# Transformer decoder: causal, cross and latent attention with expert feed-forward layers

A Trainium2 kernel in raw Bass, and a series of changes to it. Each change is traced through the code, then its result is given.

The kernel keeps 1024 tokens of width 128 in SBUF and passes them through a series of blocks, each holding at most one program per engine, ordered by semaphores. `project_small_heads` splits queries and keys into three bf16 parts and sends them to DRAM. `attend_small_heads` loads six part products per head into Kst and Qst, where row ROW of each 64-row half carries ones on the key side and the negated maximum on the query side. The PE scores and weighs, the scalar engine evacuates and negates, the vector engine takes maxima and normalises, and gpsimd stages Vst and clears buffers. PSUM banks 5 to 7 are handed round in one fixed order of items, guarded by `wait_place`.

## The inputs

The reference program's inputs, by name, type and shape:

~~~text
x: float32 [1, 1024, 128]
ctx_768: float32 [1, 6404, 96]
L0_attn_w_q: float32 [128, 128]
L0_attn_w_k: float32 [128, 128]
L0_attn_w_v: float32 [128, 128]
L0_attn_w_o: float32 [128, 128]
L0_xattn_wq: float32 [128, 128]
L0_xattn_bq: float32 [128]
L0_xattn_wk: float32 [96, 128]
L0_xattn_bk: float32 [128]
L0_xattn_wv: float32 [96, 128]
L0_xattn_bv: float32 [128]
L0_xattn_wo: float32 [128, 128]
L0_xattn_bo: float32 [128]
L0_ffn_rw1: float32 [128, 512]
L0_ffn_rb1: float32 [512]
L0_ffn_rw2: float32 [512, 8]
L0_ffn_rb2: float32 [8]
L0_ffn_W1: float32 [8, 128, 512]
L0_ffn_b1: float32 [8, 512]
L0_ffn_W2: float32 [8, 512, 128]
L0_ffn_b2: float32 [8, 128]
L1_attn_Wq: float32 [128, 128]
L1_attn_bq: float32 [128]
L1_attn_Wdown: float32 [128, 32]
L1_attn_bdown: float32 [32]
L1_attn_Wup: float32 [32, 256]
L1_attn_bup: float32 [256]
L1_attn_Wout: float32 [128, 128]
L1_attn_bout: float32 [128]
L1_xattn_w_q: float32 [128, 1024]
L1_xattn_w_kv: float32 [96, 2048]
L1_xattn_w_out: float32 [1024, 128]
L1_xattn_b_out: float32 [128]
L1_ffn_Wg: float32 [128, 8]
L1_ffn_bg: float32 [8]
L1_ffn_W1: float32 [8, 128, 512]
L1_ffn_W2: float32 [8, 512, 128]
L1_ffn_W3: float32 [8, 128, 512]
~~~

## The kernel

This version passes the check below. Parts that the changes do not touch are left out, as marked.

~~~python
from contextlib import ExitStack
import numpy as np
import concourse.bass as bass
from concourse import mybir
from concourse.alu_op_type import AluOpType as ALU
F32, BF16, F32R = mybir.dt.float32, mybir.dt.bfloat16, mybir.dt.float32r
ACT = mybir.ActivationFunctionType
AX = mybir.AxisListType.X
P = 128
T, D = 1024, 128
TT = T // P
HALF = 512
HALVES = T // HALF
HEADS, DH = 16, D // 16
NCTX, DC = 6404, 96
KT = -(-NCTX // P)
NPAD = KT * P
LAST_ROWS = NCTX - (KT - 1) * P
EPS = 1e-5
MASKED = -1e30
GROUP = 4
GROUPS = HEADS // GROUP
PARTS = 3
PRODUCTS = ((0, 0), (0, 1), (1, 0), (1, 1), (0, 2), (2, 0))
ROWS = (0, 8, 16, 24, 40, 48)
ROW = 32
DH2 = 64
FF, FC, EXPERTS = 512, 4, 8
LATENT = 32
class Mem:
# ... lines 31 to 37 left out
    def sb(self, name, shape, dtype=F32):
        return self.stack.enter_context(self.nc.sbuf_tensor(f"{self.prefix}_{name}", shape, dtype))
    def sem(self, name):
        self.sems.append(self.nc.alloc_semaphore(name=f"{self.prefix}_{name}"))
        return self.sems[-1]
# ... lines 43 to 49 left out
def flat(t):
    return t.rearrange("p a b -> p (a b)")
def layernorm(nc, name, x, xn, xnT, ident, PS):
    with ExitStack() as stack:
        m = Mem(nc, stack, name)
        stat = m.sb("stat", [P, TT])
        var = m.sb("var", [P, TT])
        rstd = m.sb("rstd", [P, TT])
        power = m.sb("power", [P, TT])
        square = m.sb("square", [P, TT, D])
        chain, power_set = m.sem("chain"), m.sem("power_set")
        var_ready, rstd_ready, xn_ready = m.sem("var_ready"), m.sem("rstd_ready"), m.sem("xn_ready")
        turned, copied = m.sem("turned"), m.sem("copied")
        block = stack.enter_context(nc.Block())
        @block.vector
        def _(dve):
            step = chained(dve, chain)
            step(dve.tensor_reduce(stat[:, :], x[:, :, :], AX, ALU.add))
            step(dve.tensor_scalar(stat[:, :], stat[:, :], 1.0 / D, None, ALU.mult))
            step(dve.tensor_tensor(xn[:, :, :], x[:, :, :], stat[:, :].unsqueeze(2).to_broadcast([P, TT, D]),
                                   ALU.subtract))
            step(dve.tensor_tensor(square[:, :, :], xn[:, :, :], xn[:, :, :], ALU.mult))
            step(dve.tensor_reduce(var[:, :], square[:, :, :], AX, ALU.add))
            dve.tensor_scalar(var[:, :], var[:, :], 1.0 / D, EPS, ALU.mult, ALU.add).then_inc(var_ready, 1)
            dve.wait_ge(rstd_ready, 1)
            dve.tensor_tensor(xn[:, :, :], xn[:, :, :], rstd[:, :].unsqueeze(2).to_broadcast([P, TT, D]),
                              ALU.mult).then_inc(xn_ready, 1)
            dve.wait_ge(turned, 1)
            dve.tensor_copy(xnT[:, 0:HALF], PS[:, 0, :]).then_inc(copied, 1)
        @block.gpsimd
        def _(pool):
            pool.memset(power[:, :], -0.5).then_inc(power_set, 1)
            pool.wait_ge(power_set, 1)
            pool.wait_ge(var_ready, 1)
            pool.tensor_tensor(rstd[:, :], var[:, :], power[:, :], ALU.pow).then_inc(rstd_ready, 1)
        @block.tensor
        def _(pe):
            pe.wait_ge(xn_ready, 1)
            for t in range(TT):
                i = pe.transpose(PS[:, t // 4, (t % 4) * P:(t % 4 + 1) * P], xn[:, t, :], ident[:, :])
                if t % 4 == 3:
                    i.then_inc(turned, 1)
        @block.scalar
        def _(act):
            act.wait_ge(turned, 2)
            act.activation(xnT[:, HALF:T], PS[:, 1, :], ACT.Copy).then_inc(copied, 1)
def project_small_heads(nc, name, m, PS, keysT, krows, nkeys, wk, wv, qsrcT, wq, bq, kparts, qparts, Vall,
                        spare=None):
    ntiles = -(-nkeys // P)
    RING = 3
    fills = [("q", f * HALF, HALF) for f in range(HALVES)]
    fills += [("k", c, min(HALF, ntiles * P - c)) for c in range(0, ntiles * P, HALF)]
    with ExitStack() as stack:
        s = Mem(nc, stack, name)
        rest = s.sb("rest", [P, 2, HALF])
        parts = s.sb("parts", [P, RING, PARTS, HALF], BF16)
        biased = s.sb("biased", [P, 2, HALF])
        filled, biased_ok, part1, rest1 = s.sem("filled"), s.sem("biased_ok"), s.sem("part1"), s.sem("rest1")
        part2, part3 = s.sem("part2"), s.sem("part3")
        out = [s.sem(f"out{b}") for b in range(RING)]
        v_filled, v_copied, ones_set = s.sem("v_filled"), s.sem("v_copied"), s.sem("ones_set")
        vbanks = -(-ntiles // 4)
        block = stack.enter_context(nc.Block())
        @block.tensor
        def _(pe):
            for n, (kind, c, w) in enumerate(fills):
                if n >= 2:
                    pe.wait_ge(rest1, n - 1)
                if kind == "q":
                    i = pe.matmul(PS[:, n % 2, 0:w], wq, qsrcT[0:P, c:c + w], start=True, stop=True)
                else:
                    i = pe.matmul(PS[:, n % 2, 0:w], wk, keysT[0:krows, c:c + w], start=True, stop=True)
                i.then_inc(filled, 1)
            for t in range(ntiles):
                b = t // 4
                if t % 4 == 0 and b >= 4:
                    pe.wait_ge(v_copied, b - 3)
                i = pe.matmul(PS[:, 4 + b % 4, (t % 4) * P:(t % 4 + 1) * P], keysT[0:krows, t * P:(t + 1) * P], wv,
                              start=True, stop=True)
                if t % 4 == 3 or t == ntiles - 1:
                    i.then_inc(v_filled, 1)
        @block.scalar
        def _(act):
            def second(n):
                w = fills[n][2]
                act.wait_ge(rest1, n + 1)
                act.activation(parts[:, n % RING, 1, 0:w], rest[:, n % 2, 0:w], ACT.Copy).then_inc(part2, 1)
            for n, (kind, c, w) in enumerate(fills):
                act.wait_ge(filled, n + 1)
                if n >= RING:
                    act.wait_ge(out[n % RING], 16 * PARTS * (n // RING))
                if kind == "q":
                    if n >= 2:
                        act.wait_ge(rest1, n - 1)
                    act.activation(biased[:, n % 2, 0:w], PS[:, n % 2, 0:w], ACT.Identity,
                                   bias=bq if bq is not None else 0.0).then_inc(biased_ok, 1)
                    act.wait_ge(biased_ok, n + 1)
                source = biased if kind == "q" else PS
                act.activation(parts[:, n % RING, 0, 0:w], source[:, n % 2, 0:w], ACT.Copy).then_inc(part1, 1)
                if n >= 1:
                    second(n - 1)
            second(len(fills) - 1)
        @block.vector
        def _(dve):
            def third(n):
                w = fills[n][2]
                dve.wait_ge(part2, n + 1)
                dve.tensor_tensor(parts[:, n % RING, 2, 0:w], rest[:, n % 2, 0:w], parts[:, n % RING, 1, 0:w],
                                  ALU.subtract).then_inc(part3, 1)
            for n, (kind, c, w) in enumerate(fills):
                dve.wait_ge(part1, n + 1)
                if n >= 2:
                    dve.wait_ge(part3, n - 1)
                source = biased if kind == "q" else PS
                dve.tensor_tensor(rest[:, n % 2, 0:w], source[:, n % 2, 0:w], parts[:, n % RING, 0, 0:w],
                                  ALU.subtract).then_inc(rest1, 1)
                if n >= 1:
                    third(n - 1)
            third(len(fills) - 1)
            for b in range(vbanks):
                k = min(4, ntiles - 4 * b)
                dve.wait_ge(v_filled, b + 1)
                dve.tensor_copy(Vall[:, 4 * b:4 * b + k, :, 0:DH],
                                PS[:, 4 + b % 4, 0:k * P].rearrange("p (t h d) -> p t h d", t=k, h=HEADS)
                                ).then_inc(v_copied, 1)
        @block.gpsimd
        def _(pool):
            pool.memset(Vall[:, 0:ntiles, :, DH:DH + 1], 1.0).then_inc(ones_set, 1)
            if nkeys % P:
                pool.wait_ge(ones_set, 1)
                pool.memset(Vall[:, ntiles - 1, :, DH:DH + 1], 0.0).then_inc(ones_set, 1)
                pool.wait_ge(ones_set, 2)
                pool.memset(Vall[0:nkeys % P, ntiles - 1, :, DH:DH + 1], 1.0).then_inc(ones_set, 1)
            if spare is not None:
                spare(pool)
        @block.sync
        def _(sp):
            for n, (kind, c, w) in enumerate(fills):
                sp.wait_ge(part3, n + 1)
                dst = qparts if kind == "q" else kparts
                for j in range(PARTS):
                    sp.dma_start(dst[j, :, c:c + w], parts[:, n % RING, j, 0:w]).then_inc(out[n % RING], 16)
            for b in range(RING):
                sp.wait_ge(out[b], 16 * PARTS * len(fills[b::RING]))
def attend_small_heads(nc, name, PS, ident, kparts, qparts, Vall, Kst, Qst, Vst, O, nkeys, masks, spare=None):
    scale = 1.0 / float(np.sqrt(DH))
    causal = masks is not None
    NT = -(-nkeys // P)
    NCH = -(-nkeys // HALF)
    PIECE = 4
    PIECES = -(-NCH // PIECE)
    UNITS = GROUPS * HALVES
    QT = HALF // P
    RING, PV, SIDE, BANKS = 3, 4, 5, 3
    AHEAD = 4 if causal else 10
    LOADS = 16 * 2 * len(PRODUCTS)
    def keys_of(n):
        return (n % HALVES + 1) * HALF if causal else nkeys
    def tiles_of(n):
        return -(-keys_of(n) // P)
    def items_of(n):
        items = []
        for c in range(-(-keys_of(n) // HALF)):
            for a in range(2):
                for qt in range(QT):
                    end = (n % HALVES * QT + qt + 1) * P if causal else nkeys
                    if c * HALF < end:
                        items.append(("m", n, c, a, qt, min(HALF, end - c * HALF)))
# ... lines 218 to 221 left out
    STEPS = base[UNITS]
# ... lines 223 to 247 left out
    assert [i for i in order if i[0] == "m"] == maxima
    place, freed, n_dve, n_neg = {}, [], 0, 0
    for item in order:
        place[item] = len(freed)
        if item[0] == "m":
            freed += [("dve", n_dve + 1), ("dve", n_dve + 2)]
            n_dve += 2
        elif item[0] == "o":
            freed.append(("dve", n_dve + 1))
            n_dve += 1
        else:
            freed.append(("neg", n_neg + 2))
            n_neg += 2
    maximum_number = {item: i for i, item in enumerate(maxima)}
    turn_number = {item: i for i, item in enumerate(i for i in order if i[0] == "t")}
    def bank(p):
        return SIDE + p % BANKS
    def cols(n):
        return slice(n % HALVES * HALF, (n % HALVES + 1) * HALF)
    PSf = PS[:, :, :].rearrange("p a b -> p (a b)")
    with ExitStack() as stack:
# ... lines 269 to 272 left out
        heads_out = m.sb("heads_out", [P, HALF])
        inv = m.sb("inv", [P, QT, GROUP])
        pieces_set, staged, row_cleared = m.sem("pieces_set"), m.sem("staged"), m.sem("row_cleared")
        first_loaded = [m.sem(f"first_loaded{i}") for i in range(PIECES)]
        k_loaded, q_loaded = [m.sem("k_loaded0"), m.sem("k_loaded1")], [m.sem("q_loaded0"), m.sem("q_loaded1")]
        max_scored, dve_freed, top_ready = m.sem("max_scored"), m.sem("dve_freed"), m.sem("top_ready")
        top_turned, negated = m.sem("top_turned"), m.sem("negated")
        scored, exped, pv_done = m.sem("scored"), m.sem("exped"), m.sem("pv_done")
        out_copied, out_turned, inverted = m.sem("out_copied"), m.sem("out_turned"), m.sem("inverted")
        block = stack.enter_context(nc.Block())
        @block.gpsimd
        def _(pool):
            for g in range(GROUPS):
                if g >= 1:
                    pool.wait_ge(pv_done, base[2 * g])
                pool.tensor_copy(Vst[:, :, :, 0:DH + 1],
                                 Vall[:, 0:NT, g * GROUP:(g + 1) * GROUP, :]).then_inc(staged, 1)
                if spare is not None:
                    pool.wait_ge(staged, g + 1)
                    spare(pool, g)
                if 2 <= g + 1 < GROUPS:
                    pool.wait_ge(scored, 2 * base[2 * g])
                    pool.wait_ge(staged, g + 1)
                    for s in range(2):
                        r = 64 * s + ROW
                        pool.memset(Qst[r:r + 1, (g + 1) % 2, :, :], 0.0).then_inc(row_cleared, 1)
                        pool.wait_ge(row_cleared, 2 * (g - 1) + s + 1)
        @block.sync
        def _(sp):
            def load(dst, src, g, at, part_of, done):
                for i, r in enumerate(ROWS):
                    heads = src[PRODUCTS[i][part_of], g * GROUP * DH:(g + 1) * GROUP * DH, at].rearrange(
                        "(a s d) n -> s d a n", s=2, d=DH)
                    for s in range(2):
                        sp.dma_start(dst[64 * s + r:64 * s + r + DH, g % 2, :, at], heads[s]).then_inc(done, 16)
            load(Qst, qparts, 0, slice(0, T), 1, q_loaded[0])
            for i, done in enumerate(first_loaded):
                load(Kst, kparts, 0, slice(i * PIECE * HALF, min(NT * P, (i + 1) * PIECE * HALF)), 0, done)
            for g in range(1, GROUPS):
                if g >= 2:
                    sp.wait_ge(scored, 2 * base[2 * (g - 1)])
                load(Qst, qparts, g, slice(0, T), 1, q_loaded[g % 2])
                load(Kst, kparts, g, slice(0, NT * P), 0, k_loaded[g % 2])
        @block.tensor
        def _(pe):
            def wait_place(p):
                if p >= BANKS:
                    who, count = freed[p - BANKS]
                    pe.wait_ge(dve_freed if who == "dve" else negated, count)
            def take(item):
                p, n = place[item], item[1]
                g = n // HALVES
                if item[0] == "m":
# ... lines 326 to 369 left out
            def score(j, a):
# ... lines 371 to 378 left out
                for s in range(2):
                    rows = slice(64 * s, 64 * s + 64)
                    i = pe.matmul(PS[:, 2 * (e % 2) + s, :], Kst[rows, g % 2, a, kt * P:(kt + 1) * P],
                                  Qst[rows, g % 2, a, cols(n)], start=True, stop=not masked, tile_position=(64 * s, 0))
                if masked:
                    identb, _, by_key = masks
# ... lines 385 to 388 left out
            def weigh(j):
# ... lines 390 to 392 left out
                if kt == 0:
                    if n >= 1:
                        pe.wait_ge(out_copied, n)
                    if n % HALVES == 0:
                        pe.wait_ge(staged, n // HALVES + 1)
                for k in range(GROUP):
                    i = pe.matmul(PS[32 * k:32 * k + 32, PV, :], Vst[:, kt, k, :], prob[:, j % RING, k, :],
                                  start=(kt == 0), stop=(kt == tiles_of(n) - 1), tile_position=(0, 32 * k))
                i.then_inc(pv_done, 1)
# ... lines 402 to 417 left out
        def _(act):
            def negate(item):
                n, a = item[1], item[2]
                act.wait_ge(top_turned, turn_number[item] + 1)
                for s in range(2):
                    r = 64 * s + ROW
                    act.activation(Qst[r:r + 1, n // HALVES % 2, a, cols(n)], PS[r:r + 1, bank(place[item]), :], ACT.Copy,
                                   scale=-1.0).then_inc(negated, 1)
            def copy_out(n):
# ... lines 427 to 449 left out
        @block.vector
        def _(dve):
            def take(item):
                p, n = place[item], item[1]
                if item[0] == "m":
                    c, a, qt, w = item[2:]
                    dve.wait_ge(max_scored, maximum_number[item] + 1)
                    for s in range(2):
                        k = (a * QT + qt) * 2 + s
                        dve.tensor_reduce(top_piece[:, n % 2, k, c:c + 1], PS[:, bank(p + s), 0:w], AX,
                                          ALU.max).then_inc(dve_freed, 1)
                    if maximum_number[item] + 1 == ends[n]:
                        dve.wait_ge(dve_freed, freed[p + 1][1])
                        dve.tensor_reduce(top[:, n % 2, :], top_piece[:, n % 2, :, :], AX, ALU.max
                                          ).then_inc(top_ready, 1)
                elif item[0] == "o":
                    g = n // HALVES
                    dve.wait_ge(out_turned, n + 1)
                    if n >= 1:
                        dve.wait_ge(dve_freed, freed[place[("o", n - 1)]][1])
                    turned = PS[:, bank(p), :].rearrange("p (t j c) -> p t j c", t=QT, j=GROUP)
                    dve.reciprocal(inv[:, :, :], turned[:, :, :, DH:DH + 1].rearrange("p t j c -> p t (j c)")
                                   ).then_inc(inverted, 1)
                    dve.wait_ge(inverted, n + 1)
                    out = O[:, n % HALVES * QT:(n % HALVES + 1) * QT, g * GROUP * DH:(g + 1) * GROUP * DH]
                    dve.tensor_tensor(out.rearrange("p t (j d) -> p t j d", d=DH), turned[:, :, :, 0:DH],
                                      inv[:, :, :].unsqueeze(3).to_broadcast([P, QT, GROUP, DH]),
                                      ALU.mult).then_inc(dve_freed, 1)
            dve.memset(top_piece[:, :, :, :], MASKED).then_inc(pieces_set, 1)
            dve.wait_ge(pieces_set, 1)
            for item in first:
                take(item)
            for j in range(STEPS):
                for item in plan[j]:
                    take(item)
            for item in last_items:
                take(item)
def project_out(nc, name, PS, O, x, w, bias_row, ones_row, ident):
    with ExitStack() as stack:
        m = Mem(nc, stack, name)
        OT = m.sb("OT", [P, T])
        turned, copied, summed, added = m.sem("turned"), m.sem("copied"), m.sem("summed"), m.sem("added")
        block = stack.enter_context(nc.Block())
        @block.tensor
        def _(pe):
            for t in range(TT):
                i = pe.transpose(PS[:, t // 4, (t % 4) * P:(t % 4 + 1) * P], O[:, t, :], ident[:, :])
                if t % 4 == 3:
                    i.then_inc(turned, 1)
            pe.wait_ge(copied, 2)
            for t in range(TT):
                at = PS[:, 2 + t // 4, (t % 4) * P:(t % 4 + 1) * P]
                i = pe.matmul(at, OT[:, t * P:(t + 1) * P], w, start=True, stop=bias_row is None)
                if bias_row is not None:
                    i = pe.matmul(at, ones_row, bias_row, start=False, stop=True)
            i.then_inc(summed, 1)
        @block.scalar
        def _(act):
            for b in range(2):
                act.wait_ge(turned, b + 1)
                act.activation(OT[:, b * HALF:(b + 1) * HALF], PS[:, b, :], ACT.Copy).then_inc(copied, 1)
        @block.vector
        def _(dve):
            dve.wait_ge(summed, 1)
            dve.tensor_tensor(flat(x[:, :, :]), flat(x[:, :, :]), flat(PS[:, 2:4, :]), ALU.add).then_inc(added, 1)
def attend_over_heads(nc, name, PS, xnT, O, A, ones_row):
    HQ = DH // 2
    of_pool = [n for n in range(2 * TT) if n % 3 != 2]
    SCORES_OF_POOL = len([n for n in of_pool if n < TT])
# ... lines 519 to 528 left out
    with ExitStack() as stack:
        m = Mem(nc, stack, name)
        wq, wdown = m.sb("wq", [P, D]), m.sb("wdown", [P, LATENT])
        wup, bq = m.sb("wup", [LATENT + 1, 2 * D]), m.sb("bq", [1, D])
        bdown, trig = m.sb("bdown", [LATENT, 1]), m.sb("trig", [P, 2, TT, HQ])
        latent = m.sb("latent", [LATENT + 1, T])
# ... lines 535 to 549 left out
        def _(sp):
            for dst, src in ((wq[:, :], A["mla_wq"]), (wdown[:, :], A["mla_wdown"]), (wup[:, :], A["mla_wup"]),
                             (bq[:, :], A["mla_bq"]), (bdown[:, :], A["mla_bdown"]), (trig[:, :, :, :], A["trig"])):
                sp.dma_start(dst, src).then_inc(loaded, 16)
        @block.tensor
        def _(pe):
            pe.wait_ge(loaded, 96)
            for hf in range(HALVES):
                i = pe.matmul(PS[0:LATENT, hf, :], wdown[:, :], xnT[:, hf * HALF:(hf + 1) * HALF],
                              start=True, stop=True)
            i.then_inc(lat_filled, 1)
            for t in range(TT):
                at = PS[:, 2 + t // 4, (t % 4) * P:(t % 4 + 1) * P]
                pe.matmul(at, xnT[:, t * P:(t + 1) * P], wq[:, :], start=True, stop=False)
                i = pe.matmul(at, ones_row, bq[:, :], start=False, stop=True)
            i.then_inc(filled, 1)
            pe.wait_ge(lat_ready, 1)
            pe.wait_ge(one_set, 1)
            for t in range(TT):
                i = pe.matmul(PS[:, 4 + t // 2, (t % 2) * 2 * D:(t % 2 + 1) * 2 * D], latent[:, t * P:(t + 1) * P],
                              wup[:, :], start=True, stop=True)
            i.then_inc(filled, 1)
        @block.scalar
        def _(act):
            act.wait_ge(lat_filled, 1)
            act.activation(latent[0:LATENT, :], flat(PS[0:LATENT, 0:2, :]), ACT.Identity,
                           bias=bdown[:, :]).then_inc(lat_ready, 1)
            act.wait_ge(filled, 1)
            act.activation(flat(raw_q[:, :, :]), flat(PS[:, 2:4, :]), ACT.Copy).then_inc(copied, 1)
            act.wait_ge(filled, 2)
            kv = PS[:, 4:8, :].rearrange("p b (u h c) -> p (b u) h c", u=2, h=HEADS)
            act.activation(raw_k[:, :, :, :], kv[:, :, :, 0:DH], ACT.Copy).then_inc(copied, 1)
            act.activation(v[:, :, :, :], kv[:, :, :, DH:2 * DH], ACT.Copy).then_inc(copied, 1)
            act.wait_ge(shifted, 1)
            a = att[:, :, :, :].rearrange("p t h g -> p (t h g)")
            act.activation(a, a, ACT.Exp, scale=1.0 / float(np.sqrt(DH))).then_inc(exped, 1)
# ... lines 586 to 596 left out
        def _(pool):
            pool.memset(latent[LATENT:LATENT + 1, :], 1.0).then_inc(one_set, 1)
            pool.wait_ge(copied, 2)
            pool.wait_ge(loaded, 96)
            rope(pool, chained(pool, pchain), k, raw_k, u1[:, :, :, :], u2[:, :, :, :], k_ready)
            pool.wait_ge(k_ready, 1)
            pool.wait_ge(q_ready, 1)
            for i, n in enumerate(of_pool):
                if i >= 2:
                    pool.wait_ge(reduced, i - 1)
                if i == SCORES_OF_POOL:
                    pool.wait_ge(divided, 1)
                product(pool, n, prod[:, i % 2, :], q, k, att, v).then_inc(multiplied, 1)
# ... lines 610 to 648 left out
def attend_wide_heads(nc, name, PS, ident, ctxT, xnT, x, O, A, ones_row):
    scale = DH2 ** -0.5
    KF = -(-NPAD // HALF)
    VF = -(-KT // 4)
    MF = -(-NCTX // HALF)
    PAIRS = HEADS // 2
    RING = 6
    QH = TT // HALVES
    PV, SIDE, BANKS = 4, 5, 3
# ... lines 658 to 665 left out
    MAX_AT = KT - 4
# ... lines 667 to 680 left out
    BY_ACT = ("v", "next v", "t")
    HI_COPIES = {"q": 2, "k": 1}
    def acts(order, n):
        return len([item for item in order[:n] if item[0] in BY_ACT])
# ... lines 685 to 688 left out
    NFIRST, NSIDE = len(first), len(orders[False])
    assert NSIDE % BANKS == 0
    AF, DF, CF = acts(first, NFIRST), dves(first, NFIRST), copies(first, NFIRST)
    NA, ND, NC = acts(orders[False], NSIDE), dves(orders[False], NSIDE), copies(orders[False], NSIDE)
# ... lines 693 to 709 left out
    with ExitStack() as stack:
# ... lines 711 to 760 left out
        def _(sp):
            def load_head(head, u):
                sp.dma_start(wk[:, u, :].unsqueeze(1), A["x1_wk"][:, head, :]).then_inc(w_loaded[u], 16)
                sp.dma_start(wq[:, u, :].unsqueeze(1), A["x1_wq"][:, head, :]).then_inc(w_loaded[u], 16)
            def load_out(head, u):
                sp.dma_start(wo[:, u, :].unsqueeze(1), A["x1_wo"][:, head, :]).then_inc(wo_loaded[u], 16)
            def load_values(cols, u):
                sp.dma_start(wv[:, u, :], A["x1_wv"][:, cols]).then_inc(wv_loaded[u], 16)
            sp.dma_start(bo[:, :], A["x1_bo"]).then_inc(bo_loaded, 16)
            for u in range(2):
                load_head(bass.ds(u, 1), u)
                load_out(bass.ds(u, 1), u)
                load_values(bass.ds(u * DH2, DH2), u)
            sp.wait_ge(side_filled, first.index(("k", KF - 1)) + 1)
            load_head(bass.ds(2, 1), 0)
            used = orders[False].index(("k", KF - 1)) + 1
            values_used = orders[False].index(("v", VF - 1)) + 1
            with sp.Fori(0, PAIRS - 1) as p:
                for u in range(2):
                    sp.wait_ge(side_filled, side_base(p * 2 + u) + max(used, values_used))
                    load_head(bass.ds(2 * p + (u + 3), 1), 1 - u)
                    load_out(bass.ds(2 * p + (u + 2), 1), u)
                    load_values(bass.ds((2 * p + (u + 2)) * DH2, DH2), u)
            sp.wait_ge(side_filled, side_base(HEADS - 2) + (orders[False].index(finish[-1]) + 1))
            load_out(bass.ds(HEADS, 1), 0)
            sp.wait_ge(w_loaded[0], 32 * (PAIRS + 1))
        @block.tensor
        def _(pe):
            def side(item, i, v, act0, dve0, copy0, order):
                bank = bank_of(i if order is not first else i - NFIRST)
                before = i - BANKS
                if before >= 0:
                    if order[before][0] in BY_ACT:
                        pe.wait_ge(act_freed, act0 + acts(order, before + 1))
                    else:
                        pe.wait_ge(dve_freed, dve0 + dves(order, before + 1))
                elif order is not first:
                    whole = orders[False]
                    if whole[before][0] in BY_ACT:
                        pe.wait_ge(act_freed, act0 - (NA - acts(whole, NSIDE + before + 1)))
                    else:
                        pe.wait_ge(dve_freed, dve0 - (ND - dves(whole, NSIDE + before + 1)))
                if item[0] == "s":
                    for t in range(QH):
# ... lines 805 to 824 left out
                elif item[0] == "m":
# ... lines 826 to 828 left out
                    if qt == 0:
                        pe.wait_ge(hi_copied, copy0 + copies(order, order.index(("k", f)) + 1))
                        if f == 0:
                            pe.wait_ge(dve_freed, dve0 + dves(order, order.index(("q", HALVES - 1)) + 1))
                    ins = pe.matmul(PS[:, bank, 0:w], qA[:, v, qt * P:(qt + 1) * P], kA[:, v, c:c + w],
                                    start=True, stop=True)
# ... lines 835 to 840 left out
            def head(p, u, h, last):
# ... lines 842 to 846 left out
                if not last:
                    pe.wait_ge(w_loaded[v], (p + 1 + u) * 32)
                    pe.wait_ge(wv_loaded[v], (p + 1 + u) * 16)
                pe.wait_ge(dve_freed, dve_base(h))
                pe.wait_ge(act_freed, act_base(h) - 1)
                def take(item):
# ... lines 853 to 919 left out
        def _(act):
            def side(item, i, h, v):
                if item[0] not in BY_ACT and item[0] not in HI_COPIES:
                    return
                bank = bank_of(i if h is not None else i - NFIRST)
                act.wait_ge(side_filled, (i + 1) if h is None else side_base(h) + (i + 1))
                if item[0] == "q":
                    cols = slice(item[1] * HALF, (item[1] + 1) * HALF)
# ... lines 928 to 974 left out
        def _(dve):
            def side(item, i, h, v, order, outputs):
# ... lines 977 to 983 left out
                if item[0] == "q":
                    cols = slice(item[1] * HALF, (item[1] + 1) * HALF)
                    dve.wait_ge(hi_copied, copied)
                    dve.tensor_tensor(qA[DH2:P, v, cols], PS[DH2:P, bank, :], qA[DH2:P, v, cols].bitcast(F32),
                                      ALU.subtract).then_inc(dve_freed, 1)
                elif item[0] == "k":
                    c = item[1] * HALF
                    w = min(HALF, NPAD - c)
                    dve.wait_ge(hi_copied, copied)
                    dve.tensor_tensor(kB[0:DH2, v, c:c + w], PS[0:DH2, bank, 0:w],
                                      kA[0:DH2, v, c:c + w].bitcast(F32), ALU.subtract).then_inc(dve_freed, 1)
                elif item[0] == "m":
                    qt, f = item[1], item[2]
                    w = min(HALF, NCTX - f * HALF)
                    dve.wait_ge(side_filled, filled)
                    dve.tensor_reduce(top_piece[:, qt, f:f + 1], PS[:, bank, 0:w], AX, ALU.max).then_inc(dve_freed, 1)
                elif item[0] == "s":
                    tokens = slice(item[1] * QH, (item[1] + 1) * QH)
                    dve.wait_ge(side_filled, filled)
                    dve.reciprocal(inv[:, tokens], PS[:, bank, 0:QH]).then_inc(dve_freed, 1)
                    dve.wait_ge(dve_freed, freed)
                else:
                    dve.wait_ge(side_filled, filled)
                    dve.wait_ge(added, outputs * (HALVES * (QH - 1)) + 1)
                    for j in range(QH):
                        t = item[1] * QH + j
                        ins = dve.scalar_tensor_tensor(x[:, t, :], PS[:, bank, j * D:(j + 1) * D], inv[:, t:t + 1],
                                                       x[:, t, :], ALU.mult, ALU.add)
                        ins.then_inc(*((added, 1) if j < QH - 1 else (dve_freed, 1)))
            def maximum(freed):
                dve.wait_ge(dve_freed, freed)
                dve.tensor_reduce(top[:, :], top_piece[:, :, :], AX, ALU.max).then_inc(top_ready, 1)
            def head(p, u, h, last):
# ... lines 1017 to 1042 left out
            dve.wait_ge(added, (HEADS + 1) * HALVES * (QH - 1) + 1)
            dve.wait_ge(dve_freed, dve_base(HEADS - 1) + dves(ends, len(ends)))
            dve.tensor_tensor(flat(x[:, :, :]), flat(x[:, :, :]), flat(PS[:, 0:2, :]), ALU.add).then_inc(bias_added, 1)
def experts(nc, name, PS, ident, xn, xnT, x, A, ones_row, second):
    W = 3
    with ExitStack() as stack:
# ... lines 1049 to 1073 left out
        FILLS = FC * HALVES
        n_small = 2 if second else 5
        @block.sync
        def _(sp):
            sp.dma_start(bias_g[:, :], A[name + "_bg"]).then_inc(small, 16)
            if second:
                sp.dma_start(wg[:, 0, :], A[name + "_wg"]).then_inc(small, 16)
            else:
                for dst, src in ((wg[:, :, :], "_wg"), (rw1[:, :], "_rw1"), (rb1[:, :], "_rb1"),
                                 (b2[:, :, :], "_b2")):
                    sp.dma_start(dst, A[name + src]).then_inc(small, 16)
            def load(e, u):
                sp.dma_start(w1[:, u, :].unsqueeze(1), A[name + "_w1"][:, e, :]).then_inc(w_loaded[u], 16)
                sp.dma_start(w2[:, u, :, :].unsqueeze(1), A[name + "_w2"][:, e, :, :]).then_inc(w_loaded[u], 16)
                if second:
                    sp.dma_start(w3[:, u, :].unsqueeze(1), A[name + "_w3"][:, e, :]).then_inc(w_loaded[u], 16)
                else:
                    sp.dma_start(b1[:, u, :].unsqueeze(1), A[name + "_b1"][:, e, :]).then_inc(w_loaded[u], 16)
            load(bass.ds(0, 1), 0)
            load(bass.ds(1, 1), 1)
            with sp.Fori(0, EXPERTS // 2 - 1) as i:
                for u in range(2):
                    sp.wait_ge(y_filled, i * 2 + (u + 1))
                    load(bass.ds(i * 2 + (u + 2), 1), u)
        @block.gpsimd
        def _(pool):
            for e in range(EXPERTS):
                pool.memset(order[:, :, e:e + 1], float(EXPERTS - e)).then_inc(order_set, 1)
# ... lines 1102 to 1154 left out
        def _(act):
# ... lines 1156 to 1164 left out
            with act.Fori(0, EXPERTS // 2) as i2:
                for u in range(2):
                    e = i2 * 2 + u
                    if not second:
                        act.wait_ge(w_loaded[u], (i2 + 1) * (16 * W))
                    if second:
# ... lines 1171 to 1183 left out
        def _(dve):
# ... lines 1185 to 1191 left out
            for top, hot in ((m1, hot1), (m2, hot2)):
# ... lines 1193 to 1196 left out
                step(dve.tensor_tensor(hot[:, :, :], order[:, :, :], wide(kmax), ALU.is_equal))
                if hot is hot1:
                    step(dve.tensor_scalar(key[:, :, :], hot[:, :, :], -3e38, None, ALU.mult))
                    step(dve.tensor_tensor(sc[:, :, :], sc[:, :, :], key[:, :, :], ALU.add))
# ... lines 1201 to 1233 left out
def decoder(nc, A, out):
    with ExitStack() as stack:
        m = Mem(nc, stack, "k")
        PS = stack.enter_context(nc.psum_tensor("PS", [P, 8, HALF], F32))
        x, xn, xnT = m.sb("x", [P, TT, D]), m.sb("xn", [P, TT, D]), m.sb("xnT", [P, T])
        O = m.sb("O", [P, TT, D])
# ... lines 1240 to 1243 left out
        kparts = nc.dram_tensor("kparts", (PARTS, P, NPAD), BF16, kind="Internal").ap()
        qparts = nc.dram_tensor("qparts", (PARTS, P, T), BF16, kind="Internal").ap()
        kparts0 = nc.dram_tensor("kparts0", (PARTS, P, T), BF16, kind="Internal").ap()
        qparts0 = nc.dram_tensor("qparts0", (PARTS, P, T), BF16, kind="Internal").ap()
        with ExitStack() as s_cross:
            c = Mem(nc, s_cross, "cross")
            cw, wkv, bq, bo = (c.sb("w", [P, 2, D]), c.sb("wkv", [DC + 1, 2, D]), c.sb("bq", [P, 1]),
                               c.sb("bo", [1, D]))
            Kcross, Qcross = c.sb("Kstack", [P, 2, 2, NPAD], BF16), c.sb("Qstack", [P, 2, 2, T], BF16)
            Vcross = c.sb("Vst", [P, KT, GROUP, 32])
            ctx_loaded, cross_cleared = c.sem("ctx_loaded"), c.sem("cleared")
            def ones_rows(pool, stack_, s, keys, done):
                r = 64 * s + ROW
                return pool.memset(stack_[r:r + 1, :, :, 0:keys], 1.0).then_inc(done, 1)
            def clear_cross(pool, g):
# ... lines 1259 to 1261 left out
                elif g == 1:
                    pool.memset(Qcross[:, :, :, :], 0.0).then_inc(cross_cleared, 1)
                    pool.memset(Vcross[:, :, :, :], 0.0).then_inc(cross_cleared, 1)
                    pool.wait_ge(cross_cleared, 3)
                    ones_rows(pool, Kcross, 0, NCTX, cross_cleared)
                    pool.wait_ge(cross_cleared, 4)
                elif g == 2:
                    ones_rows(pool, Kcross, 1, NCTX, cross_cleared)
                    pool.wait_ge(cross_cleared, 5)
            with ExitStack() as s0:
                a = Mem(nc, s0, "self")
                w = a.sb("w", [P, 4, D])
                Vall = a.sb("Vall", [P, TT, HEADS, DH + 1])
                Kstack, Qstack = a.sb("Kstack", [P, 2, 2, T], BF16), a.sb("Qstack", [P, 2, 2, T], BF16)
                Vst = a.sb("Vst", [P, TT, GROUP, 32])
                by_query, by_key = a.sb("by_query", [P, P], BF16), a.sb("by_key", [P, 2 * HALF - P], BF16)
                with ExitStack() as s1:
                    b = Mem(nc, s1, "start")
                    loaded, set_, made = b.sem("loaded"), b.sem("set"), b.sem("made")
                    block = s1.enter_context(nc.Block())
                    @block.sync
                    def _(sp):
                        sp.dma_start(x[:, :, :], A["x"].rearrange("(t p) d -> p t d", p=P)).then_inc(loaded, 16)
                        sp.dma_start(w[:, :, :], A["self_w"]).then_inc(loaded, 16)
                        for dst, src in ((cw[:, :, :], "x0_w"), (wkv[:, :, :], "x0_wkv"), (bq[:, :], "x0_bq"),
                                         (bo[:, :], "x0_bo")):
                            sp.dma_start(dst, A[src]).then_inc(ctx_loaded, 16)
                        for at in range(0, NPAD, HALF):
                            cols = slice(at, min(NPAD, at + HALF))
                            sp.dma_start(ctxT[:, cols], A["ctxT"][:, cols]).then_inc(ctx_loaded, 16)
                        sp.wait_ge(loaded, 32)
                    @block.gpsimd
                    def _(pool):
                        pool.memset(ident[:, :], 0.0).then_inc(set_, 1)
                        pool.memset(identb[:, :], 0.0).then_inc(set_, 1)
                        pool.memset(by_query[:, :], 0.0).then_inc(set_, 1)
                        pool.memset(by_key[:, :], 0.0).then_inc(set_, 1)
                        pool.memset(ones[:, :], 1.0).then_inc(set_, 1)
                        pool.wait_ge(set_, 5)
                        for t in (ident, identb):
                            pool.affine_select(out=t[:, :], in_=t[:, :], compare_op=ALU.not_equal, fill=1.0, base=0,
                                               pattern=[[-1, P]], channel_multiplier=1).then_inc(made, 1)
                        pool.affine_select(out=by_query[:, :], in_=by_query[:, :], compare_op=ALU.is_ge, fill=MASKED,
                                           base=0, pattern=[[-1, P]], channel_multiplier=1).then_inc(made, 1)
                        pool.affine_select(out=by_key[:, :], in_=by_key[:, :], compare_op=ALU.is_ge, fill=MASKED,
                                           base=-(HALF - P), pattern=[[1, 2 * HALF - P]],
                                           channel_multiplier=-1).then_inc(made, 1)
                self_cleared = a.sem("cleared")
                def clear_self(pool):
                    pool.memset(Kstack[:, :, :, :], 0.0).then_inc(self_cleared, 1)
                    pool.wait_ge(self_cleared, 1)
                    ones_rows(pool, Kstack, 0, T, self_cleared)
                    pool.wait_ge(self_cleared, 2)
                    ones_rows(pool, Kstack, 1, T, self_cleared)
                    pool.wait_ge(self_cleared, 3)
                    pool.memset(Qstack[:, :, :, :], 0.0).then_inc(self_cleared, 1)
                    pool.wait_ge(self_cleared, 4)
                    pool.memset(Vst[:, :, :, :], 0.0).then_inc(self_cleared, 1)
                layernorm(nc, "norm0", x, xn, xnT, ident, PS)
                project_small_heads(nc, "proj0", a, PS, xnT, P, T, w[:, 1, :], w[:, 2, :], xnT, w[:, 0, :], None,
                                    kparts0, qparts0, Vall, clear_self)
                attend_small_heads(nc, "att0", PS, ident, kparts0, qparts0, Vall, Kstack, Qstack, Vst, O, T,
                                   (identb, by_query, by_key), clear_cross)
                project_out(nc, "out0", PS, O, x, w[:, 3, :], None, ones_row, ident)
            with ExitStack() as s0:
                a = Mem(nc, s0, "cross1")
                Vall = a.sb("Vall", [P, KT, HEADS, DH + 1])
                layernorm(nc, "norm1", x, xn, xnT, ident, PS)
                with ExitStack() as s1:
                    block = s1.enter_context(nc.Block())
                    @block.sync
                    def _(sp):
                        sp.wait_ge(ctx_loaded, 16 * (4 + -(-NPAD // HALF)))
                project_small_heads(nc, "proj1", a, PS, ctxT, DC + 1, NCTX, wkv[:, 0, :], wkv[:, 1, :], xnT,
                                    cw[:, 0, :], bq[:, :], kparts, qparts, Vall)
                attend_small_heads(nc, "att1", PS, ident, kparts, qparts, Vall, Kcross, Qcross, Vcross, O, NCTX, None)
                project_out(nc, "out1", PS, O, x, cw[:, 1, :], bo[:, :], ones_row, ident)
        layernorm(nc, "norm2", x, xn, xnT, ident, PS)
        experts(nc, "f0", PS, ident, xn, xnT, x, A, ones_row, False)
# ... lines 1341 to 1349 left out
                def _(sp):
                    sp.dma_start(wout[:, :], A["mla_wout"]).then_inc(loaded, 16)
                    sp.dma_start(bout[:, :], A["mla_bout"]).then_inc(loaded, 16)
                    sp.wait_ge(loaded, 32)
# ... lines 1354 to 1364 left out
            def _(sp):
                sp.dma_start(out.rearrange("o (t p) d -> p (o t) d", p=P), x[:, :, :]).then_inc(stored, 16)
                sp.wait_ge(stored, 16)
# ... lines 1368 to 1406 left out
def kernel(**inputs):
# ... lines 1408 to 1411 left out
    for name, a in layouts(inputs).items():
        a = np.ascontiguousarray(a)
        arrays[f"in_{name}"] = a
        A[name] = nc.dram_tensor(f"in_{name}", a.shape, mybir.dt.from_np(a.dtype), kind="ExternalInput").ap()
    out = nc.dram_tensor("out_x", (1, T, D), F32, kind="ExternalOutput").ap()
# ... lines 1417 to 1420 left out
~~~

## The check

Each version is built for the chip and then run in the instruction-level simulator with its race detector on. The run must end, and the outputs must be finite and agree with the reference within bounds. A version can fail by a data race (a PSUM bank conflict among them), a semaphore race, a deadlock, NaN or inf, wrong values, a read of memory that it has not written, or a refusal by the build. The simulator fills memory that was never written with NaN and refuses most reads of bytes that still belong to an earlier tile.

## Change 1, to the kernel above

~~~diff
--- before.py
+++ after.py
@@ -93,8 +93,7 @@
         def _(act):
             act.wait_ge(turned, 2)
             act.activation(xnT[:, HALF:T], PS[:, 1, :], ACT.Copy).then_inc(copied, 1)
-def project_small_heads(nc, name, m, PS, keysT, krows, nkeys, wk, wv, qsrcT, wq, bq, kparts, qparts, Vall,
-                        spare=None):
+def project_small_heads(nc, name, m, PS, keysT, krows, nkeys, wk, wv, qsrcT, wq, bq, kparts, qparts, Vall):
     ntiles = -(-nkeys // P)
     RING = 3
     fills = [("q", f * HALF, HALF) for f in range(HALVES)]
@@ -180,8 +179,6 @@
                 pool.memset(Vall[:, ntiles - 1, :, DH:DH + 1], 0.0).then_inc(ones_set, 1)
                 pool.wait_ge(ones_set, 2)
                 pool.memset(Vall[0:nkeys % P, ntiles - 1, :, DH:DH + 1], 1.0).then_inc(ones_set, 1)
-            if spare is not None:
-                spare(pool)
         @block.sync
         def _(sp):
             for n, (kind, c, w) in enumerate(fills):
@@ -1306,20 +1303,15 @@
                         pool.affine_select(out=by_key[:, :], in_=by_key[:, :], compare_op=ALU.is_ge, fill=MASKED,
                                            base=-(HALF - P), pattern=[[1, 2 * HALF - P]],
                                            channel_multiplier=-1).then_inc(made, 1)
-                self_cleared = a.sem("cleared")
-                def clear_self(pool):
-                    pool.memset(Kstack[:, :, :, :], 0.0).then_inc(self_cleared, 1)
-                    pool.wait_ge(self_cleared, 1)
-                    ones_rows(pool, Kstack, 0, T, self_cleared)
-                    pool.wait_ge(self_cleared, 2)
-                    ones_rows(pool, Kstack, 1, T, self_cleared)
-                    pool.wait_ge(self_cleared, 3)
-                    pool.memset(Qstack[:, :, :, :], 0.0).then_inc(self_cleared, 1)
-                    pool.wait_ge(self_cleared, 4)
-                    pool.memset(Vst[:, :, :, :], 0.0).then_inc(self_cleared, 1)
+                        pool.memset(Kstack[:, :, :, :], 0.0).then_inc(set_, 1)
+                        pool.memset(Qstack[:, :, :, :], 0.0).then_inc(set_, 1)
+                        pool.memset(Vst[:, :, :, :], 0.0).then_inc(set_, 1)
+                        pool.wait_ge(set_, 8)
+                        for s in range(2):
+                            ones_rows(pool, Kstack, s, T, set_)
                 layernorm(nc, "norm0", x, xn, xnT, ident, PS)
                 project_small_heads(nc, "proj0", a, PS, xnT, P, T, w[:, 1, :], w[:, 2, :], xnT, w[:, 0, :], None,
-                                    kparts0, qparts0, Vall, clear_self)
+                                    kparts0, qparts0, Vall)
                 attend_small_heads(nc, "att0", PS, ident, kparts0, qparts0, Vall, Kstack, Qstack, Vst, O, T,
                                    (identb, by_query, by_key), clear_cross)
                 project_out(nc, "out0", PS, O, x, w[:, 3, :], None, ones_row, ident)
~~~

The change moves the clearing of Kstack, Qstack and Vst and the writing of Kstack's ones rows from `clear_self`, run inside `project_small_heads`, to the gpsimd program of the start block, counted on `set_`. Two things are to be checked: whether each `ones_rows` write to Kstack is ordered after its zeroing memset, and whether every clear lands before `attend_small_heads` loads or reads the three buffers.

Eight memsets increment `set_` before the wait: those of `ident`, `identb`, `by_query`, `by_key` and `ones`, then those of Kstack, Qstack and Vst. The four `affine_select` results count on `made`, so `pool.wait_ge(set_, 8)` passes only when all eight memsets, Kstack's among them, are complete. Both `ones_rows` writes follow that wait. They go to rows 32 and 96, share no byte and need no order between them.

After them the gpsimd program of `layernorm` issues `pool.memset(power[:, :], -0.5)` on 128 partitions and waits for `power_set`. The Trainium skill's GPSIMD Engine Reference states that a core starts an instruction after finishing its share of the one before, and that completion needs all eight cores. `power_set` at 1 therefore covers every clear. The `ones_rows` writes and this memset share partitions 32 and 96, and the end of the start block parts them. A block's end, with the `all_engine_barrier` of `zero_semaphores` behind it, must complete its compute instructions: `project_out` ends with a write of x, counted on `added`, that nothing waits for, and the next `layernorm` reads x in its first vector instruction in the passing kernel. `rstd_ready` comes after it and holds the vector engine, `xn_ready` the PE, `turned` the scalar engine, and `sp.wait_ge(part3, n + 1)` holds sync behind later vector work. The loads, the matmul reads, the copy into Vst and `negate` all follow the clears. `load` fills rows 0 to 31 and 40 to 55 of each half, so the ones survive.

Verdict: it passes the check.

Result: the version passed the check.

## Change 2, to the kernel above

~~~diff
--- before.py
+++ after.py
@@ -180,8 +180,6 @@
                 pool.memset(Vall[:, ntiles - 1, :, DH:DH + 1], 0.0).then_inc(ones_set, 1)
                 pool.wait_ge(ones_set, 2)
                 pool.memset(Vall[0:nkeys % P, ntiles - 1, :, DH:DH + 1], 1.0).then_inc(ones_set, 1)
-            if spare is not None:
-                spare(pool)
         @block.sync
         def _(sp):
             for n, (kind, c, w) in enumerate(fills):
~~~

The change removes the `spare(pool)` call from the gpsimd program of `project_small_heads`, while the `spare` parameter and the passing of `clear_self` stay. Two things are to be checked: whether every byte of Kstack, Qstack and Vst that the matmuls of `attend_small_heads` read has been written, and whether the rows at ROW and 64 + ROW of Kstack hold 1.0 when `score` reads them.

`load` writes DH = 8 rows at each of the six ROWS in each half of 64, which is rows 0 to 31 and 40 to 55, 48 rows in all. `negate` and the gpsimd row memsets write only row ROW = 32 of a half. Rows 33 to 39 and 56 to 63 of Qstack got their zeros from the memset in `clear_self`, which is still passed in but no longer called. The matmul in `score` takes `Qst[rows, g % 2, a, cols(n)]` over all 64 rows, so 15 rows of Qst in each half are read without a write.

Rows 32 and 96 of Kst got 1.0 from the `ones_rows` calls in `clear_self`, and `load` skips them. The same matmul reads them, so this fault stands beside the Qst gap. Vst has another: the copy fills columns 0 to 8 of 32 and `weigh` reads all 32, but `weigh` needs `prob`, which comes from the scores, so it is met later. On a chip, stale bytes would enter every score of `att0`.

Verdict: it reads memory that it has not written, or goes out of bounds.

Result: the version read memory that it had not written, or went out of bounds.

~~~text
RuntimeError: Attempt to read data for sbuf tensor self_Qstack (id: 24) accessed memory that's partially uninitialized
~~~

## Change 3, to the kernel above

~~~diff
--- before.py
+++ after.py
@@ -465,8 +465,6 @@
                 elif item[0] == "o":
                     g = n // HALVES
                     dve.wait_ge(out_turned, n + 1)
-                    if n >= 1:
-                        dve.wait_ge(dve_freed, freed[place[("o", n - 1)]][1])
                     turned = PS[:, bank(p), :].rearrange("p (t j c) -> p t j c", t=QT, j=GROUP)
                     dve.reciprocal(inv[:, :, :], turned[:, :, :, DH:DH + 1].rearrange("p t j c -> p t (j c)")
                                    ).then_inc(inverted, 1)
~~~

The change removes the vector engine's wait on `dve_freed` for the previous "o" item, which stood before the reciprocal in `attend_small_heads`. Two things are to be checked: whether the previous item's `tensor_tensor` has finished reading `inv` before the reciprocal overwrites it, and whether `out_turned` at n + 1 implies, through `wait_place`, that `dve_freed` has counted that previous item.

`inv` is a single buffer, [P, QT, GROUP], used by all eight units. For unit n the reciprocal writes it, `dve.wait_ge(inverted, n + 1)` follows, and the `tensor_tensor` reads it and adds 1 to `dve_freed`. Before the reciprocal the "o" branch now holds only `dve.wait_ge(out_turned, n + 1)`. Queue order likely does not replace the lost wait: the Trainium skill's page on VectorE's perf modes says, of a read after a write, that the drain between two ops is not a data-visibility fence.

`out_turned` comes from the PE, whose `wait_place(p)` waits on `freed[p - BANKS]`, three places back. An "o" item one or two places before p lies outside it. In the last unit, n = 7, every "m" and "t" item precedes the first score, which reads the row that `negate` fills. In the tail no "m" item is left to bring a `dve_freed` wait, and the "o" items of units 6 and 7 stand side by side. Unit 7's reciprocal can thus overwrite `inv` while unit 6's `tensor_tensor` is reading it, an unordered write after a read.

Verdict: it fails with a data race.

Result: the version failed with a data race.

~~~text
RaceCondition: Single-core race (core 0)
WRITE(att0_inv) without proper synchronization with prior op READ(att0_inv) which is DVE instruction #233, but this WRITE is only synchronized with DVE instructions through #232.
Prior Instruction I-2493 : DVE TensorTensor wait:S[att0_inverted]>=7 out=[dt.float32@k_O_set+96:[[1024, 128], [128, 4], [1, 32]]] in=[dt.float32@PS_set+3072:[[4096, 128], [32, 16], [1, 8]], dt.float32@att0_inv_set:[[16, 128], [1, 16], [0, 8]]] op=AluOpType.mult  update:S[att0_dve_freed]++1
Current Instruction I-2495 : DVE Reciprocal wait:S[att0_out_turned]>=8 out=[dt.float32@att0_inv_set:[[16, 128], [1, 16]]] in=[dt.float32@PS_set+3592:[[4096, 128], [32, 16]]]  update:S[att0_inverted]++1
~~~
